# A change to a kernel

A Trainium2 kernel in raw Bass for eight cores. Each change is traced through the code before it is run; then its result is given, and at the end why.

## The inputs

From the reference program:

~~~python
kernel_name = 'mk_adj_preln_d2_adj_r2_8a7747'
~~~

The reference program's inputs, by name, type and shape, before any split over the cores:

~~~text
x: float32 [1354, 128]
adj: float32 [1354, 1354]
L0_gnn_weight: float32 [128, 128]
L0_gnn_bias: float32 [128]
L1_gnn_Wq: float32 [1024, 128]
L1_gnn_Wk: float32 [1024, 128]
L1_gnn_Wv: float32 [1024, 128]
L1_gnn_Wo: float32 [128, 1024]
~~~

## The kernel

This version passes the check below. Parts that the changes do not touch are left out, as marked.

~~~python
import struct
import concourse.bass as bass
from concourse import mybir
from contextlib import ExitStack
F32 = mybir.dt.float32
F16 = mybir.dt.float16
ALU = mybir.AluOpType
ACT = mybir.ActivationFunctionType
AX_X = mybir.AxisListType.X
N, D, H = 1354, 128, 8
P = 128
CORES = 8
C = D * H
HEADS = D // CORES
EXTRA = 96
TILES = -(-N // P)
FULL = N // TILES
ROWS = FULL + 1
LASTROW = FULL * TILES
PADN = TILES * P
ROWPAD = TILES * ROWS
LEADROWS = 11
OUTROWS = 170
MINE = 182
HALF = MINE // 2
BLOCKS = [(0, HALF), (HALF, MINE - 1 - HALF)]
STREAM = (MINE - 1) * D
OBLOCKS = OUTROWS + 1
FIRST_ROWS = 36
STORES = [(0, 0, FIRST_ROWS), (0, FIRST_ROWS, BLOCKS[0][1] - FIRST_ROWS), (1, 0, BLOCKS[1][1])]
Z = 4
ZW = D // Z
LN_EPS = 1e-5
LOWEST = -3e38
MIN_NORM = 1e-15
MAX_NORM = 1.0 - 0.004
ARTANH_CLIP = 1.0 - 2.0 ** -23
ARTANH_MAX_NORM = 3.1063029
SCALE = float(D) ** -0.5
BANK = 512
PAIRS = 512
POOLW_QUIET = 520
EDGES = (0, BANK, N - BANK, N)
EXP_COLS = [(a, b - a) for a, b in zip(EDGES, EDGES[1:])]
SUMW = 339
SUM_COLS = [(c * SUMW, min(SUMW, N - c * SUMW)) for c in range(4)]
SLOTS = 3
LAST_BLOCK, EDGE = divmod(D + (HEADS - 1) * N, D)
LAST_COLS = [(max(0, g * SLOTS * D - EDGE), min(N, (g + 1) * SLOTS * D - EDGE)) for g in range(4)]
LEAST_SUM = 1e-37
TWO_ONES = struct.unpack("<f", struct.pack("<2e", 1.0, 1.0))[0]
EXTRA_TILES = [(0, 5), (5, 10), (10, TILES)]
VROW = H + 1
LEAD = 4
EXPS_AFTER = ((6,), (2, 5, 6))
MAXIMA_AFTER = ((4,), (1, 3, 4))
EXTRA_TURN = 3
GROUPS = (0, P // 2)
SPLIT_ROWS = 4 * H
MAX_ROWS = SPLIT_ROWS + 1
SCORE_ROWS = SPLIT_ROWS + 2
WARM = (4, 2, 9, 8, 2, 0, 1)
LAG = 4
QUARTER = BANK // D
ROW_BANKS = [(b, QUARTER * b, min(QUARTER, TILES - QUARTER * b)) for b in range(-(-TILES // QUARTER))]
LAST_LAG = 2
QUIET = (HEADS - 1) * TILES - LEAD
OUT_ROWS = [HALF, LAST_BLOCK - HALF]
def stream_at(h):
    return LEADROWS * D + (h - 1) * N
def queries(h):
    return (0, N) if h else (N - EXTRA, EXTRA)
def order_of_maxima():
    order = [(h, s) for h in range(1, HEADS + 1) for s in range(TILES)]
    return order[:EXTRA_TURN] + [(0, 0)] + order[EXTRA_TURN:]
def max_tiles(h):
    return TILES if h else 1
def weighed_before(h):
    return len(EXTRA_TILES) + (h - 1) * TILES if h else 0
def parts_before(h):
    return len(EXTRA_TILES) + (h - 1) * 2 * TILES if h else 0
def lag_at(g):
    return max(LAST_LAG, LAG - max(0, g - QUIET + 1))
def sums_beside(h, i):
    g = (h - 1) * TILES + i
    return [(1 + n // TILES, n % TILES) for n in range(max(0, g - lag_at(g - 1)), g - lag_at(g) + 1)]
def sums_before(h):
    return 1 + (h - 1) * TILES if h else 0
def build_block(nc, x, x_mine, adj_t, adj_mine, w0_t, bias, carry, wqk, wv, wo, earlier, out):
    ctx = ExitStack()
    with ctx:
        def sb(name, shape, dt=F32):
            return ctx.enter_context(nc.sbuf_tensor(name, shape, dt))
        def ps(name, shape):
            return ctx.enter_context(nc.psum_tensor(name, shape, F32))
        def sem(name):
            return ctx.enter_context(nc.semaphore(name))
        q_split = nc.dram_tensor("q_split", (2 * H, STREAM), F16, kind="Internal").ap()
        k_split = nc.dram_tensor("k_split", (2 * H, STREAM), F16, kind="Internal").ap()
        pair_split = nc.dram_tensor("pair_split", (2 * H, STREAM // 2), F16, kind="Internal").ap()
        v_rows = nc.dram_tensor("v_rows", (STREAM, VROW), F32, kind="Internal").ap()
        o_cols = nc.dram_tensor("o_cols", (VROW, OBLOCKS * D), F32, kind="Internal").ap()
# ... lines 103 to 108 left out
        def in_ring(words):
            ring_at[0] += words
            return ring[:, ring_at[0] - words:ring_at[0]]
# ... lines 112 to 116 left out
        w0_sb = in_ring(D + 1)
        wqk_sb = in_ring(2 * C).rearrange("p (w h j) -> p w h j", w=2, h=H)
        wv_sb = in_ring(C)
        stage_words = 2 * H * D + H * D // 2
        stage = []
# ... lines 122 to 124 left out
        x_rows = sb("x_rows", [P, TILES, D])
        bias_b = sb("bias_b", [P, D])
# ... lines 127 to 130 left out
        stat = sb("stat", [P, len(stat_names), TILES + 1])
        at_stat = {name: i for i, name in enumerate(stat_names)}
        mine_x = sb("mine_x", [P, 2, D])
        mine_sup = sb("mine_sup", [P, 2, D])
        mine_relu = sb("mine_relu", [P, 2, D])
# ... lines 136 to 144 left out
        v_stage = [sb(f"v_stage{k}", [P, D * VROW]) for k in range(2)]
# ... lines 146 to 156 left out
        wpair_sb = sb("wpair_sb", [P, H, D // 2])
# ... lines 158 to 161 left out
        pair_ops = [sb(f"pair_ops{b}", [P, PAIRS], F16) for b in range(3)]
# ... lines 163 to 172 left out
        o_t = sb("o_t", [P, H, MINE])
# ... lines 174 to 178 left out
        y_ps = [s_ps[:, 2, 0:D], t_ps[:, 1, 0:D]]
        max_banks = [(a[:, 0, 0:PAIRS], a[:, 1, 0:PAIRS], a[:, 2, 0:N - 2 * PAIRS]) for a in (s_ps, t_ps)]
        pair_ps = t_ps[:, 0:2, :].rearrange("p b c -> p (b c)")
        third_ps = [t_ps[:, 2, :], s_ps[:, 3, :]]
        proj_bank = [t_ps[:, b, :] for b in range(3)] + [o_ps[:]] + [s_ps[:, b, :] for b in range(3)]
        dot_ps = o_ps[:, 0:TILES]
        adj_ps = s_ps[:, 3, :]
        x_loaded, w0_loaded, bias_loaded, w_loaded = sem("x_loaded"), sem("w0_loaded"), sem("bias_loaded"), sem("w_loaded")
        adj_loaded = [sem(f"adj_loaded{i}") for i in range(3)]
        adj_mine_loaded, mine_loaded, wo_loaded = sem("adj_mine_loaded"), sem("mine_loaded"), sem("wo_loaded")
        ident_set, pads_set, ones_set, o_pads_set = sem("ident_set"), sem("pads_set"), sem("ones_set"), sem("o_pads_set")
        stat_set, dve_step = sem("stat_set"), sem("dve_step")
        stat_ready, stat_done, scaled = sem("stat_ready"), sem("stat_done"), sem("scaled")
        rows_ready, rows_turned, rows_t_ready = sem("rows_ready"), sem("rows_turned"), sem("rows_t_ready")
        own_squared, mine_ready, mine_turned, kept_ready, blocks_ready = sem("own_squared"), sem("mine_ready"), sem("mine_turned"), sem("kept_ready"), sem("blocks_ready")
        w0_ready, mx_ready, mx_squared, dots_ready = sem("w0_ready"), sem("mx_ready"), sem("mx_squared"), sem("dots_ready")
        xt_ready, xt_last, sup_ready, support_ready = sem("xt_ready"), sem("xt_last"), sem("sup_ready"), sem("support_ready")
        adj_max_ready, top_turned, top_found, top_spread, adj_shift_ready = sem("adj_max_ready"), sem("top_turned"), sem("top_found"), sem("top_spread"), sem("adj_shift_ready")
        top_max_ready, key_bias_ready, wpair_ready, table_loaded = sem("top_max_ready"), sem("key_bias_ready"), sem("wpair_ready"), sem("table_loaded")
        e_ready = sem("e_ready")
        proj_done, high_done, low_done = sem("proj_done"), sem("high_done"), sem("low_done")
        qk_stored = [sem(f"qk_stored{i}") for i in range(len(STORES))]
        v_stored = [sem(f"v_stored{i}") for i in range(len(STORES))]
        ops_loaded = [sem(f"ops_loaded{b}") for b in range(3)]
        v_loaded = [sem(f"v_loaded{b}") for b in range(2)]
        neg_max_placed = [sem(f"neg_max_placed{b}") for b in range(2)]
        diff_ready, relu_ready = sem("diff_ready"), sem("relu_ready")
        singles_ready, singles_maxed = sem("singles_ready"), sem("singles_maxed")
        evens_ready, pairs_maxed = sem("evens_ready"), sem("pairs_maxed")
        neg_max_ready = sem("neg_max_ready")
        shifted_ready, exp_done = sem("shifted_ready"), sem("exp_done")
# ... lines 210 to 216 left out
        PADS = 3 * 5 + 4
        def ops_of(h):
            return 8 * 16 * (h // 3 + 1)
        def placed_of(h):
            return 32 * (h // 2 + 1)
        def stored_of(h):
            return 64 * (h // 2 + 1) - (48 if h % 2 == 0 else 0)
        def after_tile(h, i):
            ahead, s = h + 1 + (i + LEAD) // TILES, (i + LEAD) % TILES
            return (ahead, s) if ahead <= HEADS else None
        def max_ps(m):
            first = m <= TILES
            return max_banks[m % 2 if first else 0], 2 if first or m == TILES + 1 else 1
        def pool_queries(h, i):
            return EDGES[2] if after_tile(h, i) else POOLW_QUIET
        def tile_before(h, i):
            g = (h - 1) * TILES + i - 1
            return (1 + g // TILES, g % TILES) if g >= 0 else None
        def pairs_beside(h, i):
            before = tile_before(h, i)
            return after_tile(*before) if before else None
        def sided_before(h, i):
            return max(0, (h - 1) * TILES + i - QUIET)
        MAXIMA = order_of_maxima()
        TURN = {tile: m for m, tile in enumerate(MAXIMA)}
        FIRST_MAXIMA = MAXIMA[:1 + TILES + LEAD]
        @block.sync
        def _(sp):
            sp.dma_start(x_rows[:], x.rearrange("(p t) d -> p t d", t=TILES)).then_inc(x_loaded, 16)
            sp.dma_start(w0_sb[:, 0:D], w0_t).then_inc(w0_loaded, 16)
            sp.dma_start(bias_b[:], bias.to_broadcast([P, D])).then_inc(bias_loaded, 16)
            sp.dma_start(adj_mine_sb, adj_mine.rearrange("(p t) r -> p t r", t=TILES)).then_inc(adj_mine_loaded, 16)
            sp.dma_start(mine_x[0:HALF, :, :], x_mine.rearrange("(s p) d -> p s d", s=2)).then_inc(mine_loaded, 16)
            sp.dma_start(carry_sb[:], carry.to_broadcast([P, 2 * Z])).then_inc(mine_loaded, 16)
            sp.dma_start(wqk_sb, wqk.rearrange("p (w h j) -> p w h j", w=2, h=H)).then_inc(w_loaded, 16)
            sp.dma_start(wv_sb, wv).then_inc(w_loaded, 16)
            for i, (t0, t1) in enumerate(((0, 4), (4, 8), (8, TILES))):
                sp.dma_start(adj[:, t0:t1, :], adj_t.rearrange("(p t) n -> p t n", t=TILES)[:, t0:t1, :]).then_inc(adj_loaded[i], 16)
            sp.dma_start(wo_sb[:], wo.rearrange("p (h d) -> p h d", h=H)).then_inc(wo_loaded, 16)
            sp.dma_start(earlier_sb[:], earlier).then_inc(wo_loaded, 16)
            def load_operands(h):
                b, first = h % 3, stream_at(h)
                u0, n = queries(h)
                q_src = q_split[:, first + u0:first + u0 + n].unsqueeze(1).to_broadcast([2 * H, 2, n])
                for g in GROUPS:
                    sp.dma_start(q_ops[b][g:g + SPLIT_ROWS, 0:n], q_src).then_inc(ops_loaded[b], 16)
                for r in (0, 2 * H):
                    sp.dma_start(pair_ops[b][r:r + 2 * H, :], pair_split[:, first // 2:first // 2 + PAIRS]).then_inc(ops_loaded[b], 16)
                for g in GROUPS:
                    for r in (g, g + 2 * H):
                        sp.dma_start(k_ops[b][r:r + 2 * H, 0:N], k_split[:, first:first + N]).then_inc(ops_loaded[b], 16)
            def load_v(h):
                b, first = h % 2, stream_at(h)
                src = v_rows[first:first + LASTROW, :].rearrange("(p t) c -> p (t c)", t=TILES)
                sp.dma_start(v_sb[b][0:FULL, :], src).then_inc(v_loaded[b], 16)
                sp.dma_start(v_sb[b][FULL:ROWS, 0:VROW], v_rows[first + LASTROW:first + N, :]).then_inc(v_loaded[b], 16)
            def place_neg_max(h):
                b, q = h % 2, q_ops[h % 3]
                for g in GROUPS:
                    row = slice(g + MAX_ROWS, g + SCORE_ROWS)
                    if h:
                        sp.dma_start(q[row, 0:ROWS * TILES], neg_max[b][0:ROWS, :]).then_inc(neg_max_placed[b], 16)
                    else:
                        sp.dma_start(q[row, 0:EXTRA], neg_max[b][0:EXTRA, 0:1]).then_inc(neg_max_placed[b], 16)
            def store_sums(h):
                b = h % 2
                if h:
                    for c, (c0, w) in enumerate(SUM_COLS):
                        at = D + (h - 1) * N + c0
                        sp.dma_start(o_cols[:, at:at + w], o_sb[32 * c:32 * c + VROW, 0:w]).then_inc(sums_stored[b], 16)
                else:
                    sp.dma_start(o_cols[:, D - EXTRA:D], o_sb[0:VROW, 0:EXTRA]).then_inc(sums_stored[b], 16)
            v_by_row = v_rows.rearrange("(r j) c -> r (j c)", j=D)
            def store_qk(i):
                k, p0, n = STORES[i]
                r0 = BLOCKS[k][0] + p0
                for w, (arr, width) in enumerate(((q_split, D), (k_split, D), (pair_split, D // 2))):
                    sp.wait_ge(low_done, 5 * k + min(2 * w + 2, 5))
                    sp.dma_start(arr[:, r0 * width:(r0 + n) * width].rearrange("r (p j) -> p r j", j=width),
                                 stage[k][w][p0:p0 + n, :, :]).then_inc(qk_stored[i], 16)
            def store_v(i):
                k, p0, n = STORES[i]
                r0 = BLOCKS[k][0] + p0
                sp.wait_ge(high_done, 7 * (k + 1))
                sp.dma_start(v_by_row[r0:r0 + n, :], v_stage[k][p0:p0 + n, :]).then_inc(v_stored[i], 16)
            store_qk(0)
            sp.wait_ge(qk_stored[0], 48)
            load_operands(1)
            load_operands(0)
            store_v(0)
            load_operands(2)
            sp.wait_ge(v_stored[0], 16)
            for h in range(2):
                load_v(h)
            for i in (1, 2):
                store_qk(i)
                store_v(i)
            for h in range(2):
                sp.wait_ge(neg_max_ready, h + 1)
                place_neg_max(h)
            for i in (1, 2):
                sp.wait_ge(qk_stored[i], 48)
                sp.wait_ge(v_stored[i], 16)
            for h in range(1, HEADS + 1):
                sp.wait_ge(shifted_ready, parts_before(h))
                if h + 2 <= HEADS:
                    load_operands(h + 2)
                if h + 1 <= HEADS:
                    sp.wait_ge(tile_summed, sums_before(h))
                    load_v(h + 1)
                sp.wait_ge(sums_copied, h)
# ... lines 328 to 332 left out
                if h == HEADS - 1:
                    sp.wait_ge(o_pads_set, 1)
                    for early in (HEADS - 4, HEADS - 3):
                        sp.wait_ge(sums_stored[early % 2], stored_of(early))
                    sp.dma_start(o_rows[0][0:1, :, D - EXTRA:D], blocks[0:1, :, D - EXTRA:D]).then_inc(o_early, 16)
                    sp.dma_start(o_rows[0][1:HALF, :, :], blocks[1:HALF, :, :]).then_inc(o_early, 16)
                elif h == HEADS:
                    c0, w = SUM_COLS[3]
                    sp.dma_start(o_edge[:], o_sb[96:96 + VROW, w - EDGE:w]).then_inc(edge_placed, 16)
                    for early in (HEADS - 2, HEADS - 1):
                        sp.wait_ge(sums_stored[early % 2], stored_of(early))
# ... lines 344 to 348 left out
            sp.wait_ge(out_stored, 32)
        @block.gpsimd
        def _(pool):
            nc.gpsimd.memset(ident[:], 0.0).then_inc(ident_set, 1)
            pool.wait_ge(ident_set, 1)
            nc.gpsimd.affine_select(out=ident[:], in_=ident[:], compare_op=ALU.not_equal, fill=1.0,
                                    base=0, pattern=[[-1, P]], channel_multiplier=1).then_inc(ident_set, 1)
            pool.wait_ge(ident_set, 2)
            nc.gpsimd.memset(o_rows[0][:], 1.0).then_inc(o_pads_set, 1)
            nc.gpsimd.memset(stat[:], 1.0).then_inc(stat_set, 1)
            for k in range(2):
                nc.gpsimd.memset(v_stage[k][:], 1.0).then_inc(ones_set, 1)
            pool.wait_ge(ones_set, 2)
            nc.gpsimd.memset(ones_row[:], 1.0).then_inc(ones_set, 1)
            pool.wait_ge(ones_set, 3)
            pads = [buf[:, N:PADN] for buf in k_ops] + [buf[:].bitcast(F32) for buf in q_ops + pair_ops] + [buf[:] for buf in v_sb + part_max]
            for part in pads:
                nc.gpsimd.memset(part, 0.0).then_inc(pads_set, 1)
            for i, g in enumerate(GROUPS):
                pool.wait_ge(pads_set, len(pads) + 3 * i)
                for buf in k_ops:
                    nc.gpsimd.memset(buf[g + SPLIT_ROWS:g + 2 * SPLIT_ROWS, 0:N].bitcast(F32), TWO_ONES).then_inc(pads_set, 1)
            pool.wait_ge(pads_set, PADS)
            nc.gpsimd.memset(o_t[:], 0.0).then_inc(o_pads_set, 1)
            pool.wait_ge(w_loaded, 32)
            nc.gpsimd.tensor_tensor(wpair_sb[:], wqk_sb[:, 1, :, 1::2], wqk_sb[:, 1, :, 0::2], ALU.subtract).then_inc(wpair_ready, 1)
            tt = nc.gpsimd.tensor_tensor
            A = slice(0, ROWS)
            for t in range(TILES):
                pool.wait_ge(adj_max_ready, t + 1)
                nc.gpsimd.tensor_scalar(adj_shift[A, t:t + 1], adj_max[A, t:t + 1], -2.0, None, ALU.mult).then_inc(adj_shift_ready, 1)
            pool.wait_ge(e_ready, TILES)
            for h in range(1, HEADS + 1):
                for t in range(TILES):
                    pool.wait_ge(exp_done, parts_before(h) + 2 * t + 1)
                    cols = slice(0, pool_queries(h, t))
                    tt(probs[t][A, cols], probs[t][A, cols], adj[A, t, cols], ALU.mult).then_inc(pool_probs, 1)
        A = slice(0, ROWS)
        M = slice(0, HALF)
        def st(name, n=TILES):
            return stat[A, at_stat[name], 0:n]
        def own(name):
            return own_stat[M, at_own[name], :]
        B = TILES + 1
        def bank_of(k, c):
            return proj_bank[c if k == 0 else c % 4]
        def high_rows(c):
            r, n = 4 * (c % 2), 4 if c < 4 else H
            return slice(r, r + n) if c < 2 else slice(2 * r, 2 * (r + n), 2)
        def low_rows(c):
            r, n = 4 * (c % 2), 4 if c < 4 else H
            return slice(H + r, H + r + n) if c < 2 else slice(2 * r + 1, 2 * (r + n), 2)
        y2 = stat[A, at_stat["x2"], TILES:B]
        k_bias = stat[A, at_stat["a"], TILES:B]
        @block.scalar
        def _(act):
            asked = [0]
            def answer(dst, src, func):
                asked[0] += 1
                act.wait_ge(stat_ready, asked[0])
                nc.scalar.activation(dst, src, func).then_inc(stat_done, 1)
            def load_table(func):
                act.wait_ge(ones_set, 3)
                nc.scalar.activation(table_scratch[:], ones_row[0:1, 0:1], func).then_inc(table_loaded, 1)
            def exp_adj(t):
                act.wait_ge(adj_shift_ready, t + 1)
                nc.scalar.activation(adj[A, t, :], adj[A, t, :], ACT.Exp, bias=adj_shift[A, t:t + 1], scale=2.0).then_inc(e_ready, 1)
            for b, t0, n in ROW_BANKS:
                act.wait_ge(rows_turned, b + 1)
                nc.scalar.activation(rows_t[:, t0:t0 + n, :], s_ps[:, b, 0:n * D].rearrange("p (t r) -> p t r", r=D)[:, :, 0:ROWS],
                                     ACT.Relu).then_inc(rows_t_ready, 1)
            answer(stat[A, at_stat["sd"]:at_stat["sd"] + 2, 0:TILES], stat[A, at_stat["var"]:at_stat["var"] + 2, 0:TILES], ACT.Sqrt)
            answer(st("ln"), st("ln_arg"), ACT.Ln)
            for b, t0, n in ROW_BANKS:
                act.wait_ge(mx_ready, b + 1)
                nc.scalar.activation(square[A, t0:t0 + n, :], t_ps[A, b, 0:n * D].rearrange("p (t d) -> p t d", d=D),
                                     ACT.Square).then_inc(mx_squared, 1)
                if b == 0:
                    load_table(ACT.Sqrt)
            answer(st("mn", B), st("ms", B), ACT.Sqrt)
            answer(st("th", B), st("arg", B), ACT.Tanh)
            answer(st("n1"), st("s"), ACT.Sqrt)
            answer(st("ln"), st("ln_arg"), ACT.Ln)
            b, t0, n = ROW_BANKS[-1]
            act.wait_ge(scaled, 1)
            for i in range(n):
                nc.scalar.activation(xt[A, t0 + i, 0:D], t_ps[A, b, i * D:(i + 1) * D], ACT.Copy,
                                     scale=stat[A, at_stat["c1"], t0 + i:t0 + i + 1]).then_inc(xt_last, 1)
            load_table(ACT.Sqrt)
            act.wait_ge(table_loaded, 2)
            for s in range(2):
                act.wait_ge(sup_ready, s + 1)
                nc.scalar.activation(mine_sq[M, s, :], mine_sup[M, s, :], ACT.Square,
                                     accum_out=own_stat[M, at_own["un2"], s:s + 1]).then_inc(own_squared, 1)
            act.wait_ge(own_squared, 2)
            answer(own_stat[M, at_own["un"]:at_own["un"] + 2, :], own_stat[M, at_own["un2"]:at_own["un2"] + 2, :], ACT.Sqrt)
            answer(own("th"), own("rn"), ACT.Tanh)
            answer(own("un"), own("un2"), ACT.Sqrt)
            load_table(ACT.Exp)
            act.wait_ge(mine_turned, 1)
            act.wait_ge(mine_loaded, 32)
            for z in range(1, Z):
                nc.scalar.activation(block_t[:, z, :].rearrange("p (s r) -> p s r", s=2),
                                     s_ps[:, 2, 0:2 * D].rearrange("p (s r) -> p s r", r=D)[:, :, 0:HALF], ACT.Relu,
                                     scale=carry_sb[:, Z + z:Z + z + 1]).then_inc(kept_ready, 1)
            def high_part(k, c):
                n = BLOCKS[k][1]
                act.wait_ge(proj_done, 7 * k + c + 1)
                src = bank_of(k, c)[0:n, :]
                if c < 5:
                    w = c // 2
                    dst = stage[k][w][0:n, high_rows(c), :]
                    src = src.rearrange("p (h j) -> p h j", j=D if c < 4 else D // 2)
                else:
                    dst = v_stage[k][0:n, (c - 5) * 64 * VROW:(c - 4) * 64 * VROW].rearrange("p (j k) -> p j k", k=VROW)[:, :, 0:H]
                    src = src.rearrange("p (j k) -> p j k", k=H)
                nc.scalar.activation(dst, src, ACT.Copy).then_inc(high_done, 1)
            def relu_diff(h, s):
                m = TURN[h, s]
                act.wait_ge(diff_ready, m + 1)
                if m >= 2:
                    act.wait_ge(pairs_maxed, m - 1)
                nc.scalar.activation(diff[m % 2][:], max_ps(m)[0][0], ACT.Relu).then_inc(relu_ready, 1)
            act.wait_ge(ones_set, 2)
            exps = [0]
            def next_exp():
                if exps[0] < TILES:
                    exp_adj(exps[0])
                    exps[0] += 1
# ... lines 478 to 482 left out
            def copy_sums(h):
                act.wait_ge(tile_summed, sums_before(h + 1))
                if h >= 1:
                    act.wait_ge(sums_stored[(h - 1) % 2], stored_of(h - 1))
                nc.scalar.activation(o_sb[:], o_ps[:, 0:SUMW], ACT.Copy).then_inc(sums_copied, 1)
            def copy_turned(i):
                act.wait_ge(o_pads_set, 2)
                act.wait_ge(wo_loaded, 32)
                act.wait_ge(o_turned, i + 1)
                n, at = OUT_ROWS[i], LEADROWS + i * HALF
                nc.scalar.activation(o_t[:, :, at:at + n], turn_ps[:, :, 0:n], ACT.Copy, scale=earlier_sb[:, 1:2]).then_inc(o_t_low, 1)
            for u, (h, s) in enumerate(FIRST_MAXIMA):
                relu_diff(h, s)
                if u < TILES:
                    next_exp()
                if u == TILES + 1:
                    for i in range(len(STORES)):
                        act.wait_ge(qk_stored[i], 48)
                    act.wait_ge(key_bias_ready, 1)
                    for c, (t0, t1) in enumerate(EXTRA_TILES):
                        act.wait_ge(shifted_ready, c + 1)
                        for t in range(t0, t1):
                            ins = nc.scalar.activation(probs_extra[A, t, :], t_ps[A, c, (t - t0) * EXTRA:(t - t0 + 1) * EXTRA],
                                                       ACT.Exp, bias=key_bias[A, t:t + 1], scale=SCALE)
                        ins.then_inc(exp_done, 1)
            for h in range(1, HEADS + 1):
                for i in range(TILES):
                    if h >= 2:
                        act.wait_ge(tile_summed, sums_before(h - 1) + i + 1)
                    elif i == TILES - 1:
                        act.wait_ge(tile_summed, 1)
                    if i == (LAG if h < HEADS else LAST_LAG):
                        copy_sums(h - 1)
                    act.wait_ge(shifted_ready, parts_before(h) + 2 * i + 1)
                    nc.scalar.activation(probs[i][A, 0:EDGES[2]], pair_ps[A, 0:EDGES[2]], ACT.Exp,
                                         bias=key_bias[A, i:i + 1], scale=SCALE).then_inc(exp_done, 1)
                    if after_tile(h, i):
                        relu_diff(*after_tile(h, i))
                    act.wait_ge(shifted_ready, parts_before(h) + 2 * i + 2)
                    third = third_ps[(h * TILES + i) % 2][A, 0:EXP_COLS[2][1]]
                    nc.scalar.activation(third, third, ACT.Exp, bias=key_bias[A, i:i + 1], scale=SCALE).then_inc(exp_done, 1)
                    if (h, i) == (HEADS, 4):
                        copy_turned(0)
            copy_turned(1)
            act.wait_ge(tile_summed, sums_before(HEADS + 1))
            act.wait_ge(edge_added, 1)
            nc.scalar.activation(o_last[:], o_ps[:, 0:SLOTS * D], ACT.Copy).then_inc(sums_copied, 1)
        @block.vector
        def _(dve):
            steps = [0]
            asked = [0]
            def link(ins):
                steps[0] += 1
                ins.then_inc(dve_step, 1)
                dve.wait_ge(dve_step, steps[0])
            def ask(ins):
                asked[0] += 1
                ins.then_inc(stat_ready, 1)
            def answered():
                dve.wait_ge(stat_done, asked[0])
            tt, ts, stt = nc.vector.tensor_tensor, nc.vector.tensor_scalar, nc.vector.scalar_tensor_tensor
            recip = nc.vector.reciprocal
            link(nc.vector.memset(o_ps[:], 0.0))
            dve.wait_ge(stat_set, 1)
            dve.wait_ge(x_loaded, 16)
            for t in range(TILES):
                ins = nc.vector.bn_stats(row_stats[A, t, :], x_rows[A, t, :])
            link(ins)
            link(tt(st("mean2"), row_stats[A, :, 1], row_stats[A, :, 4], ALU.add))
            for b, t0, n in ROW_BANKS:
                stt(out=centred[A, t0:t0 + n, :], in0=st("mean2")[:, t0:t0 + n].unsqueeze(2).to_broadcast([ROWS, n, D]), scalar=-0.5,
                    in1=x_rows[A, t0:t0 + n, :], op0=ALU.mult, op1=ALU.add).then_inc(rows_ready, 1)
            link(tt(st("diff"), row_stats[A, :, 1], row_stats[A, :, 4], ALU.subtract))
            link(tt(st("m2"), row_stats[A, :, 2], row_stats[A, :, 5], ALU.add))
            link(stt(out=st("diff"), in0=st("diff"), scalar=D / 4.0, in1=st("diff"), op0=ALU.mult, op1=ALU.mult))
            link(tt(st("m2"), st("m2"), st("diff"), ALU.add))
            link(ts(st("var"), st("m2"), 1.0 / D, LN_EPS, ALU.mult, ALU.add))
            dve.wait_ge(rows_ready, len(ROW_BANKS))
            for t in range(TILES):
                ins = stt(out=square[A, t, :], in0=centred[A, t, :], scalar=0.0, in1=centred[A, t, :], op0=ALU.max, op1=ALU.mult,
                          accum_out=stat[A, at_stat["hs"], t:t + 1])
            ask(ins)
            dve.wait_ge(w0_loaded, 16)
            dve.wait_ge(bias_loaded, 16)
            stt(out=x_rows[:, 0, :], in0=w0_sb[:, 0:D], scalar=1.0, in1=bias_b[:], op0=ALU.mult, op1=ALU.mult,
                accum_out=w0_sb[:, D:D + 1]).then_inc(w0_ready, 1)
            link(stt(out=x_rows[A, 1, :], in0=bias_b[A, :], scalar=1.0, in1=bias_b[A, :], op0=ALU.mult, op1=ALU.mult,
                     accum_out=stat[A, at_stat["ms"], TILES:B]))
            def artanh_parts(norm):
                ts(st("poly"), st("z"), -1.0, 1.0, ALU.mult, ALU.add)
                tt(st("z2"), st("z"), st("z"), ALU.mult)
                ts(st("below"), st("z"), 0.1, None, ALU.is_lt)
                link(recip(st("rn"), norm))
                recip(st("inv"), st("poly"))
                ts(st("series"), st("z2"), 1.0 / 7, 1.0 / 5, ALU.mult, ALU.add)
                ts(st("half"), st("below"), -0.5, 0.5, ALU.mult, ALU.add)
                link(tt(st("near"), st("z"), st("rn"), ALU.mult))
                ask(stt(out=st("ln_arg"), in0=st("z"), scalar=1.0, in1=st("inv"), op0=ALU.add, op1=ALU.mult))
                tt(st("series"), st("series"), st("z2"), ALU.mult)
                tt(st("near"), st("near"), st("below"), ALU.mult)
                link(tt(st("far"), st("half"), st("rn"), ALU.mult))
                link(stt(out=st("series"), in0=st("series"), scalar=1.0 / 3, in1=st("z2"), op0=ALU.add, op1=ALU.mult))
                link(stt(out=st("near"), in0=st("series"), scalar=1.0, in1=st("near"), op0=ALU.add, op1=ALU.mult))
            answered()
            link(recip(st("r"), st("sd")))
# ... lines 588 to 629 left out
            answered()
            tt(st("e2"), st("e2"), st("ln"), ALU.mult)
            link(tt(st("e1"), st("e1"), st("ln"), ALU.mult))
            tt(st("c1"), st("e1"), st("g1"), ALU.add).then_inc(scaled, 1)
            tt(xt[A, :, D], st("e2"), st("g2"), ALU.add).then_inc(xt_ready, 1)
            dve.wait_ge(scaled, 1)
            for b, t0, n in ROW_BANKS[:-1]:
                tt(xt[A, t0:t0 + n, 0:D], t_ps[A, b, 0:n * D].rearrange("p (t d) -> p t d", d=D),
                   st("c1")[:, t0:t0 + n].unsqueeze(2).to_broadcast([ROWS, n, D]), ALU.mult).then_inc(xt_ready, 1)
            def adj_maximum(t):
                dve.wait_ge(adj_loaded[t // 4], 16)
                nc.vector.reduce_max(adj_max[A, t:t + 1], adj[A, t, :], AX_X).then_inc(adj_max_ready, 1)
            tiles_maxed = [0]
            def next_maximum():
                if tiles_maxed[0] < TILES:
                    adj_maximum(tiles_maxed[0])
                    tiles_maxed[0] += 1
            dve.wait_ge(mine_loaded, 32)
            dve.wait_ge(support_ready, 1)
            link(nc.vector.tensor_copy(own("w"), s_ps[M, 0:2, D]))
            for s in range(2):
                stt(out=mine_sup[M, s, :], in0=bias_b[M, :], scalar=own("w")[:, s:s + 1], in1=s_ps[M, s, 0:D],
                    op0=ALU.mult, op1=ALU.add).then_inc(sup_ready, 1)
            for s in range(2):
                dve.wait_ge(sup_ready, s + 1)
                ins = stt(out=mine_h[M, s, :], in0=mine_sup[M, s, :], scalar=0.0, in1=mine_sup[M, s, :], op0=ALU.max, op1=ALU.mult,
                          accum_out=own_stat[M, at_own["rs2"], s:s + 1])
            ask(ins)
            link(ts(mine_relu[M], mine_sup[M], 0.0, None, ALU.max))
            next_maximum()
            answered()
            link(ts(own("un"), own("un"), MIN_NORM, None, ALU.max))
            link(recip(own("f1"), own("un")))
            link(stt(out=own("f1"), in0=own("un"), scalar=ARTANH_MAX_NORM, in1=own("f1"), op0=ALU.min, op1=ALU.mult))
            link(tt(own("rn"), own("f1"), own("rs"), ALU.mult))
            ask(ts(own("rn"), own("rn"), MIN_NORM, None, ALU.max))
            dve.wait_ge(stat_ready, asked[0])
            link(recip(own("gain"), own("rn")))
            link(tt(own("gain"), own("gain"), own("f1"), ALU.mult))
            next_maximum()
            answered()
            link(stt(out=own("coef"), in0=own("th"), scalar=MAX_NORM, in1=own("gain"), op0=ALU.min, op1=ALU.mult))
            for s in range(2):
                ins = stt(out=mine_x[M, s, :], in0=mine_relu[M, s, :], scalar=own("coef")[:, s:s + 1], in1=mine_x[M, s, :],
                          op0=ALU.mult, op1=ALU.add)
            link(ins)
            for s in range(2):
                ins = nc.vector.bn_stats(mine_stats[M, s, :], mine_x[M, s, :])
            link(ins)
# ... lines 679 to 684 left out
            for s in range(2):
                ts(mine_h[M, s, :], mine_x[M, s, :], own_mv[M, s, 0:1], own("r")[:, s:s + 1], ALU.subtract, ALU.mult).then_inc(mine_ready, 1)
            dve.wait_ge(mine_turned, 1)
            link(ts(block_t[:, 0, :].rearrange("p (s r) -> p s r", s=2),
# ... lines 689 to 694 left out
            def low_part(k, c):
                n = BLOCKS[k][1]
                dve.wait_ge(high_done, 7 * k + c + 1)
                part = stage[k][c // 2]
                tt(part[0:n, low_rows(c), :], bank_of(k, c)[0:n, :].rearrange("p (h j) -> p h j", j=D if c < 4 else D // 2),
                   part[0:n, high_rows(c), :], ALU.subtract).then_inc(low_done, 1)
            next_maximum()
            for k in range(2):
# ... lines 703 to 706 left out
            def single_maximum(h, s):
                m = TURN[h, s]
                dve.wait_ge(singles_ready, m + 1)
                nc.vector.reduce_max(part_max[h % 2][:, s, 1:2], max_ps(m)[0][2], AX_X).then_inc(singles_maxed, 1)
            def pair_maximum(h, s):
                m = TURN[h, s]
                dve.wait_ge(evens_ready, m + 1)
                dve.wait_ge(relu_ready, m + 1)
                nc.vector.memset(gate[:, m % 4:m % 4 + 1], 0.0)
                d = diff[m % 2][:]
                nc.vector.tensor_tensor_reduce(out=d, in0=max_ps(m)[0][1], in1=d, scale=1.0, scalar=LOWEST, op0=ALU.add, op1=ALU.max,
                                               accum_out=part_max[h % 2][:, s, 0:1]).then_inc(pairs_maxed, 1)
            def join_parts(h):
                b, n = h % 2, max_tiles(h)
                dve.wait_ge(singles_maxed, TURN[h, n - 1] + 1)
                dve.wait_ge(pairs_maxed, TURN[h, n - 1] + 1)
                if h >= 2:
                    dve.wait_ge(neg_max_placed[b], placed_of(h - 2))
                nc.vector.tensor_reduce(neg_max[b][:, 0:n], part_max[b][:, 0:n, :], AX_X, ALU.max, negate=True).then_inc(neg_max_ready, 1)
            def side_product(h, t):
                dve.wait_ge(exp_done, parts_before(h) + 2 * t + 1)
                cols = slice(POOLW_QUIET, N - BANK)
                tt(probs[t][A, cols], probs[t][A, cols], adj[A, t, cols], ALU.mult).then_inc(side_probs, 1)
            def third_product(h, t):
                dve.wait_ge(exp_done, parts_before(h) + 2 * (t + 1))
                c0, w = EXP_COLS[2]
                tt(probs[t][A, c0:c0 + w], third_ps[(h * TILES + t) % 2][A, 0:w], adj[A, t, c0:c0 + w], ALU.mult).then_inc(vec_probs, 1)
            def recip_sums(i):
                dve.wait_ge(o_loaded if i else o_early, 16 if i else 32)
                n = OUT_ROWS[i]
                recip(recip_sum[0:n, i, :], o_rows[i][0:n, H, :]).then_inc(recip_ready, 1)
            def normalise(i):
                dve.wait_ge(recip_ready, i + 1)
                n = OUT_ROWS[i]
                part = o_rows[i][0:n, 0:H, :]
                tt(part, part, recip_sum[0:n, i, :].unsqueeze(1).to_broadcast([n, H, D]), ALU.mult).then_inc(normed, 1)
            def copy_turned(i):
                dve.wait_ge(o_t_low, i + 1)
                n, at = OUT_ROWS[i], LEADROWS + i * HALF - 1
                stt(out=o_t[:, :, at:at + n], in0=turn_ps[:, :, 0:n], scalar=earlier_sb[:, 0:1], in1=o_t[:, :, at:at + n],
                    op0=ALU.mult, op1=ALU.add).then_inc(o_t_high, 1)
            def add_residual(i):
                dve.wait_ge(y_ready, i + 1)
                tt(y_rows[M, i, :], mine_x[M, i, :], y_ps[i][M, :], ALU.add).then_inc(y_added, 1)
# ... lines 751 to 765 left out
            join_parts(1)
            def first_lead(first, last):
                for h, s in FIRST_MAXIMA[first:last]:
                    single_maximum(h, s)
                    pair_maximum(h, s)
# ... lines 771 to 809 left out
            part = o_t[:, :, at - 1:at - 1 + 4 * SLOTS]
            stt(out=part, in0=last_normed[:], scalar=earlier_sb[:, 0:1], in1=part, op0=ALU.mult, op1=ALU.add).then_inc(last_placed, 1)
            add_residual(1)
        @block.tensor
        def _(pe):
            mm = nc.tensor.matmul
            def warm(n):
                for i in range(n):
                    mm(adj_ps, ident[:], o_rows[0][:].rearrange("p c j -> p (c j)")[:, 0:BANK], start=True, stop=True)
            pe.wait_ge(ident_set, 2)
            pe.wait_ge(o_pads_set, 1)
            warm(WARM[0])
            for b, t0, n in ROW_BANKS:
# ... lines 823 to 826 left out
            warm(WARM[1])
            pe.wait_ge(w0_ready, 1)
            for b, t0, n in ROW_BANKS:
                pe.wait_ge(rows_t_ready, b + 1)
# ... lines 831 to 838 left out
            for b, t0, n in ROW_BANKS:
                if b < len(ROW_BANKS) - 1:
                    pe.wait_ge(xt_ready, b + 2)
                else:
                    pe.wait_ge(xt_last, n)
# ... lines 844 to 856 left out
            pe.wait_ge(blocks_ready, 1)
            pe.wait_ge(w_loaded, 32)
            pe.wait_ge(wpair_ready, 1)
            for k, (r0, n) in enumerate(BLOCKS):
                for c in range(7):
# ... lines 862 to 876 left out
            def max_queries(h, s, g):
                rows = slice(g, g + MAX_ROWS)
                return q_ops[h % 3][rows, s::TILES] if h else q_ops[0][rows, 0:P]
            def diff_scores(h, s):
                m = TURN[h, s]
                if s == 0:
                    pe.wait_ge(ops_loaded[h % 3], ops_of(h))
                (diff_ps, _, _), ago = max_ps(m)
                if m >= ago:
                    pe.wait_ge(relu_ready, m - ago + 1)
                else:
                    pe.wait_ge(low_done, 5 * (m + 1))
                    pe.wait_ge(high_done, 7 * (m + 1))
                mm(diff_ps, max_queries(h, s, GROUPS[0]), pair_ops[h % 3][0:MAX_ROWS, :], start=True, stop=True).then_inc(diff_ready, 1)
            def single_scores(h, s):
                m = TURN[h, s]
                (_, _, single_ps), ago = max_ps(m)
                if m >= ago:
                    pe.wait_ge(singles_maxed, m - ago + 1)
                mm(single_ps, max_queries(h, s, GROUPS[0]), k_ops[h % 3][0:MAX_ROWS, 2 * PAIRS:N], start=True, stop=True).then_inc(singles_ready, 1)
            def even_scores(h, s):
                m = TURN[h, s]
                (_, even_ps, _), ago = max_ps(m)
                if m >= ago:
                    pe.wait_ge(pairs_maxed, m - ago + 1)
                g = GROUPS[1]
                mm(even_ps, max_queries(h, s, g), k_ops[h % 3][g:g + MAX_ROWS, 0:2 * PAIRS:2], start=True, stop=True).then_inc(evens_ready, 1)
            def shifted_third(h, t, c):
                b = h % 2
                if t == 0 and c == 0:
                    pe.wait_ge(neg_max_placed[b], placed_of(h))
                if c == 0:
                    pe.wait_ge(exp_done, len(EXTRA_TILES) if h == 1 and t == 0 else parts_before(h) + 2 * t - 1)
                elif c == 2 and (h > 1 or t >= 2):
                    pe.wait_ge(vec_probs, weighed_before(h) + t - 1)
# ... lines 912 to 931 left out
            def extra_scores():
                pe.wait_ge(relu_ready, 1 + TILES)
                pe.wait_ge(singles_maxed, 1 + TILES)
                pe.wait_ge(pairs_maxed, 1 + TILES)
                pe.wait_ge(low_done, 5 * len(BLOCKS))
                pe.wait_ge(high_done, 7 * len(BLOCKS))
                pe.wait_ge(neg_max_placed[0], placed_of(0))
                for c, (t0, t1) in enumerate(EXTRA_TILES):
                    for t in range(t0, t1):
                        ins = mm(t_ps[:, c, (t - t0) * EXTRA:(t - t0 + 1) * EXTRA], k_ops[0][0:SCORE_ROWS, t::TILES], q_ops[0][0:SCORE_ROWS, 0:EXTRA],
                                 start=True, stop=True)
                    ins.then_inc(shifted_ready, 1)
            def extra_sum(c):
                if c == 0:
                    pe.wait_ge(v_loaded[0], 32)
                pe.wait_ge(vec_probs, c + 1)
                for t in range(*EXTRA_TILES[c]):
                    ins = mm(o_ps[0:VROW, 0:EXTRA], v_sb[0][0:ROWS, t * VROW:(t + 1) * VROW], probs_extra[0:ROWS, t, :],
                             start=t == 0, stop=t == TILES - 1)
                if c == len(EXTRA_TILES) - 1:
                    ins.then_inc(tile_summed, 1)
            def turn_sums(i):
                pe.wait_ge(normed, i + 1)
                if i:
                    pe.wait_ge(o_t_low, i)
                    pe.wait_ge(o_t_high, i)
                n = OUT_ROWS[i]
                for h in range(H):
                    ins = nc.tensor.transpose(turn_ps[:, h, 0:n], o_rows[i][0:n, h, :], ident[0:n, 0:n])
                ins.then_inc(o_turned, 1)
            def weigh_output(i, first, last):
                pe.wait_ge(wo_loaded, 32)
                pe.wait_ge(o_t_low, i + 1)
                pe.wait_ge(o_t_high, i + 1)
                for h in range(first, last):
                    ins = mm(y_ps[i][0:HALF, :], o_t[:, h, i * HALF:(i + 1) * HALF], wo_sb[:, h, :], start=h == 0, stop=h == H - 1)
                if last == H:
                    ins.then_inc(y_ready, 1)
            pe.wait_ge(pads_set, PADS)
            for u, (h, s) in enumerate(FIRST_MAXIMA):
# ... lines 972 to 985 left out
                elif u == 6:
                    pe.wait_ge(ones_set, 3)
                    pe.wait_ge(top_found, 1)
                    mm(adj_ps[:, P:P + 1], ones_row[:], top_one[:], start=True, stop=True).then_inc(top_spread, 1)
# ... lines 990 to 1014 left out
            pe.wait_ge(edge_placed, 16)
            mm(o_ps[0:VROW, 0:EDGE], ident[0:VROW, 0:VROW], o_edge[:], start=True, stop=True).then_inc(edge_added, 1)
            pe.wait_ge(exp_done, parts_before(HEADS + 1))
            pe.wait_ge(sums_copied, HEADS + 1)
# ... lines 1019 to 1023 left out
def kernel(x, adj, L0_gnn_weight, L0_gnn_bias, L1_gnn_Wq, L1_gnn_Wk, L1_gnn_Wv, L1_gnn_Wo):
# ... lines 1025 to 1032 left out
    def by_head(w):
        return np.asarray(w).reshape(D, H, D).transpose(2, 1, 0)
# ... lines 1035 to 1056 left out
    args = [nc.dram_tensor(n, a.shape, F32, kind="ExternalInput").ap() for n, a in in_maps[0].items()]
    out = nc.dram_tensor("out", (OUTROWS, D), F32, kind="ExternalOutput").ap()
# ... lines 1059 to 1063 left out
~~~

## The check

Each version is built for the chip and then run in the instruction-level simulator with its race detector on. The run must end, and the outputs must be finite and agree with the reference within bounds. A version can fail by a data race, a semaphore race, a deadlock, NaN or inf, wrong values, a read of memory that it has not written, or a refusal by the build. The simulator fills memory that was never written with NaN and refuses most reads of bytes that still belong to an earlier tile.

## Change 1, to the kernel above

~~~diff
--- before.py
+++ after.py
@@ -54,6 +54,7 @@
 LEAD = 4
 EXPS_AFTER = ((6,), (2, 5, 6))
 MAXIMA_AFTER = ((4,), (1, 3, 4))
+EARLY_MAXIMA = 3
 EXTRA_TURN = 3
 GROUPS = (0, P // 2)
 SPLIT_ROWS = 4 * H
@@ -197,7 +198,7 @@
         top_max_ready, key_bias_ready, wpair_ready, table_loaded = sem("top_max_ready"), sem("key_bias_ready"), sem("wpair_ready"), sem("table_loaded")
         e_ready = sem("e_ready")
         proj_done, high_done, low_done = sem("proj_done"), sem("high_done"), sem("low_done")
-        qk_stored = [sem(f"qk_stored{i}") for i in range(len(STORES))]
+        qk_stored = [[sem(f"qk_stored{i}_{w}") for w in range(3)] for i in range(len(STORES))]
         v_stored = [sem(f"v_stored{i}") for i in range(len(STORES))]
         ops_loaded = [sem(f"ops_loaded{b}") for b in range(3)]
         v_loaded = [sem(f"v_loaded{b}") for b in range(2)]
@@ -258,13 +259,19 @@
                 b, first = h % 3, stream_at(h)
                 u0, n = queries(h)
                 q_src = q_split[:, first + u0:first + u0 + n].unsqueeze(1).to_broadcast([2 * H, 2, n])
+                if h == 1:
+                    sp.wait_ge(qk_stored[0][0], 16)
                 for g in GROUPS:
                     sp.dma_start(q_ops[b][g:g + SPLIT_ROWS, 0:n], q_src).then_inc(ops_loaded[b], 16)
-                for r in (0, 2 * H):
-                    sp.dma_start(pair_ops[b][r:r + 2 * H, :], pair_split[:, first // 2:first // 2 + PAIRS]).then_inc(ops_loaded[b], 16)
+                if h == 1:
+                    sp.wait_ge(qk_stored[0][1], 16)
                 for g in GROUPS:
                     for r in (g, g + 2 * H):
                         sp.dma_start(k_ops[b][r:r + 2 * H, 0:N], k_split[:, first:first + N]).then_inc(ops_loaded[b], 16)
+                if h == 1:
+                    sp.wait_ge(qk_stored[0][2], 16)
+                for r in (0, 2 * H):
+                    sp.dma_start(pair_ops[b][r:r + 2 * H, :], pair_split[:, first // 2:first // 2 + PAIRS]).then_inc(ops_loaded[b], 16)
             def load_v(h):
                 b, first = h % 2, stream_at(h)
                 src = v_rows[first:first + LASTROW, :].rearrange("(p t) c -> p (t c)", t=TILES)
@@ -293,14 +300,13 @@
                 for w, (arr, width) in enumerate(((q_split, D), (k_split, D), (pair_split, D // 2))):
                     sp.wait_ge(low_done, 5 * k + min(2 * w + 2, 5))
                     sp.dma_start(arr[:, r0 * width:(r0 + n) * width].rearrange("r (p j) -> p r j", j=width),
-                                 stage[k][w][p0:p0 + n, :, :]).then_inc(qk_stored[i], 16)
+                                 stage[k][w][p0:p0 + n, :, :]).then_inc(qk_stored[i][w], 16)
             def store_v(i):
                 k, p0, n = STORES[i]
                 r0 = BLOCKS[k][0] + p0
                 sp.wait_ge(high_done, 7 * (k + 1))
                 sp.dma_start(v_by_row[r0:r0 + n, :], v_stage[k][p0:p0 + n, :]).then_inc(v_stored[i], 16)
             store_qk(0)
-            sp.wait_ge(qk_stored[0], 48)
             load_operands(1)
             load_operands(0)
             store_v(0)
@@ -315,7 +321,8 @@
                 sp.wait_ge(neg_max_ready, h + 1)
                 place_neg_max(h)
             for i in (1, 2):
-                sp.wait_ge(qk_stored[i], 48)
+                for w in range(3):
+                    sp.wait_ge(qk_stored[i][w], 16)
                 sp.wait_ge(v_stored[i], 16)
             for h in range(1, HEADS + 1):
                 sp.wait_ge(shifted_ready, parts_before(h))
@@ -357,26 +364,28 @@
             nc.gpsimd.memset(o_rows[0][:], 1.0).then_inc(o_pads_set, 1)
             nc.gpsimd.memset(stat[:], 1.0).then_inc(stat_set, 1)
             for k in range(2):
-                nc.gpsimd.memset(v_stage[k][:], 1.0).then_inc(ones_set, 1)
+                nc.gpsimd.memset(v_stage[k][:].rearrange("p (j k) -> p j k", k=VROW)[:, :, H], 1.0).then_inc(ones_set, 1)
             pool.wait_ge(ones_set, 2)
             nc.gpsimd.memset(ones_row[:], 1.0).then_inc(ones_set, 1)
             pool.wait_ge(ones_set, 3)
             pads = [buf[:, N:PADN] for buf in k_ops] + [buf[:].bitcast(F32) for buf in q_ops + pair_ops] + [buf[:] for buf in v_sb + part_max]
             for part in pads:
                 nc.gpsimd.memset(part, 0.0).then_inc(pads_set, 1)
+            pool.wait_ge(xt_ready, len(ROW_BANKS))
+            pool.wait_ge(w_loaded, 32)
+            nc.gpsimd.tensor_tensor(wpair_sb[:], wqk_sb[:, 1, :, 1::2], wqk_sb[:, 1, :, 0::2], ALU.subtract).then_inc(wpair_ready, 1)
+            pool.wait_ge(wpair_ready, 1)
             for i, g in enumerate(GROUPS):
                 pool.wait_ge(pads_set, len(pads) + 3 * i)
                 for buf in k_ops:
                     nc.gpsimd.memset(buf[g + SPLIT_ROWS:g + 2 * SPLIT_ROWS, 0:N].bitcast(F32), TWO_ONES).then_inc(pads_set, 1)
             pool.wait_ge(pads_set, PADS)
-            nc.gpsimd.memset(o_t[:], 0.0).then_inc(o_pads_set, 1)
-            pool.wait_ge(w_loaded, 32)
-            nc.gpsimd.tensor_tensor(wpair_sb[:], wqk_sb[:, 1, :, 1::2], wqk_sb[:, 1, :, 0::2], ALU.subtract).then_inc(wpair_ready, 1)
             tt = nc.gpsimd.tensor_tensor
             A = slice(0, ROWS)
             for t in range(TILES):
                 pool.wait_ge(adj_max_ready, t + 1)
                 nc.gpsimd.tensor_scalar(adj_shift[A, t:t + 1], adj_max[A, t:t + 1], -2.0, None, ALU.mult).then_inc(adj_shift_ready, 1)
+            nc.gpsimd.memset(o_t[:], 0.0).then_inc(o_pads_set, 1)
             pool.wait_ge(e_ready, TILES)
             for h in range(1, HEADS + 1):
                 for t in range(TILES):
@@ -418,12 +427,15 @@
                 nc.scalar.activation(rows_t[:, t0:t0 + n, :], s_ps[:, b, 0:n * D].rearrange("p (t r) -> p t r", r=D)[:, :, 0:ROWS],
                                      ACT.Relu).then_inc(rows_t_ready, 1)
             answer(stat[A, at_stat["sd"]:at_stat["sd"] + 2, 0:TILES], stat[A, at_stat["var"]:at_stat["var"] + 2, 0:TILES], ACT.Sqrt)
-            answer(st("ln"), st("ln_arg"), ACT.Ln)
-            for b, t0, n in ROW_BANKS:
+            def square_bank(b, t0, n):
                 act.wait_ge(mx_ready, b + 1)
                 nc.scalar.activation(square[A, t0:t0 + n, :], t_ps[A, b, 0:n * D].rearrange("p (t d) -> p t d", d=D),
                                      ACT.Square).then_inc(mx_squared, 1)
-                if b == 0:
+            square_bank(*ROW_BANKS[0])
+            answer(st("ln"), st("ln_arg"), ACT.Ln)
+            for bank in ROW_BANKS[1:]:
+                square_bank(*bank)
+                if bank[0] == 1:
                     load_table(ACT.Sqrt)
             answer(st("mn", B), st("ms", B), ACT.Sqrt)
             answer(st("th", B), st("arg", B), ACT.Tanh)
@@ -497,7 +509,8 @@
                     next_exp()
                 if u == TILES + 1:
                     for i in range(len(STORES)):
-                        act.wait_ge(qk_stored[i], 48)
+                        for w in range(3):
+                            act.wait_ge(qk_stored[i][w], 16)
                     act.wait_ge(key_bias_ready, 1)
                     for c, (t0, t1) in enumerate(EXTRA_TILES):
                         act.wait_ge(shifted_ready, c + 1)
@@ -552,6 +565,12 @@
             for b, t0, n in ROW_BANKS:
                 stt(out=centred[A, t0:t0 + n, :], in0=st("mean2")[:, t0:t0 + n].unsqueeze(2).to_broadcast([ROWS, n, D]), scalar=-0.5,
                     in1=x_rows[A, t0:t0 + n, :], op0=ALU.mult, op1=ALU.add).then_inc(rows_ready, 1)
+            dve.wait_ge(w0_loaded, 16)
+            dve.wait_ge(bias_loaded, 16)
+            stt(out=mine_relu[:, 0, :], in0=w0_sb[:, 0:D], scalar=1.0, in1=bias_b[:], op0=ALU.mult, op1=ALU.mult,
+                accum_out=w0_sb[:, D:D + 1]).then_inc(w0_ready, 1)
+            link(stt(out=mine_relu[A, 1, :], in0=bias_b[A, :], scalar=1.0, in1=bias_b[A, :], op0=ALU.mult, op1=ALU.mult,
+                     accum_out=stat[A, at_stat["ms"], TILES:B]))
             link(tt(st("diff"), row_stats[A, :, 1], row_stats[A, :, 4], ALU.subtract))
             link(tt(st("m2"), row_stats[A, :, 2], row_stats[A, :, 5], ALU.add))
             link(stt(out=st("diff"), in0=st("diff"), scalar=D / 4.0, in1=st("diff"), op0=ALU.mult, op1=ALU.mult))
@@ -562,12 +581,6 @@
                 ins = stt(out=square[A, t, :], in0=centred[A, t, :], scalar=0.0, in1=centred[A, t, :], op0=ALU.max, op1=ALU.mult,
                           accum_out=stat[A, at_stat["hs"], t:t + 1])
             ask(ins)
-            dve.wait_ge(w0_loaded, 16)
-            dve.wait_ge(bias_loaded, 16)
-            stt(out=x_rows[:, 0, :], in0=w0_sb[:, 0:D], scalar=1.0, in1=bias_b[:], op0=ALU.mult, op1=ALU.mult,
-                accum_out=w0_sb[:, D:D + 1]).then_inc(w0_ready, 1)
-            link(stt(out=x_rows[A, 1, :], in0=bias_b[A, :], scalar=1.0, in1=bias_b[A, :], op0=ALU.mult, op1=ALU.mult,
-                     accum_out=stat[A, at_stat["ms"], TILES:B]))
             def artanh_parts(norm):
                 ts(st("poly"), st("z"), -1.0, 1.0, ALU.mult, ALU.add)
                 tt(st("z2"), st("z"), st("z"), ALU.mult)
@@ -644,6 +657,8 @@
                 if tiles_maxed[0] < TILES:
                     adj_maximum(tiles_maxed[0])
                     tiles_maxed[0] += 1
+            for t in range(EARLY_MAXIMA):
+                next_maximum()
             dve.wait_ge(mine_loaded, 32)
             dve.wait_ge(support_ready, 1)
             link(nc.vector.tensor_copy(own("w"), s_ps[M, 0:2, D]))
@@ -656,7 +671,6 @@
                           accum_out=own_stat[M, at_own["rs2"], s:s + 1])
             ask(ins)
             link(ts(mine_relu[M], mine_sup[M], 0.0, None, ALU.max))
-            next_maximum()
             answered()
             link(ts(own("un"), own("un"), MIN_NORM, None, ALU.max))
             link(recip(own("f1"), own("un")))
@@ -666,7 +680,6 @@
             dve.wait_ge(stat_ready, asked[0])
             link(recip(own("gain"), own("rn")))
             link(tt(own("gain"), own("gain"), own("f1"), ALU.mult))
-            next_maximum()
             answered()
             link(stt(out=own("coef"), in0=own("th"), scalar=MAX_NORM, in1=own("gain"), op0=ALU.min, op1=ALU.mult))
             for s in range(2):
~~~

### Trace

1. The diff in order.
 - `EARLY_MAXIMA = 3`: a new constant.
 - `qk_stored`: three semaphores become nine, indexed `[i][w]`.
 - `load_operands`: three waits for `h == 1`, and the k loads now precede the pair loads.
 - `store_qk`: increments `qk_stored[i][w]`. The wait for 48 is removed, and the later waits are split.
 - Pool: the `v_stage` memset is narrowed to column H. `wpair` moves ahead of the `TWO_ONES` memsets, behind `xt_ready >= 3`, with a self wait. The `o_t` memset moves behind the `adj_shift` loop.
 - Scalar: `square_bank` 0 goes before the Ln answer, and the table load goes after bank 1.
 - Scalar wait on `qk_stored`: split into nine.
 - Vector: the w0 and bias dot products move earlier, with scratch output in `mine_relu` in place of `x_rows`.
 - Vector: three early `next_maximum` calls are added and two later ones removed.

2. `qk_stored`: each `[i][w]` receives exactly one DMA of 16, and each wait asks for 16, so no different increment can satisfy it. For `h == 1`, q is read after `[0][0]`, k after `[0][1]` and pairs after `[0][2]`. The stream starts at 11*128 = 1408 and the load ends at 2762, while store 0 covers 36*128 = 4608. `load_operands(0)` starts at 54 and `load_operands(2)` ends at 2762+1354 = 4116. Both follow all three waits on SP. `load_operands(3)` ends at 5470 and comes after the waits for i = 1, 2. DRAM read-after-write is closed.

3. `ops_loaded`: 2 q + 2 pair + 4 k = 8 DMAs = 128, which is the step of `ops_of`. Only the order within the eight changes, and PE waits for the full count. Six extra semaphores on top of roughly a hundred named ones stay under the 256 on the core, of which some are reserved.

4. Is a stage buffer or ring region reused too soon? Scalar waits for all nine before the first write of `probs_extra`, the same coverage as three waits for 48. SP waits for i = 1, 2 before the head loop and for i = 0 inside `load_operands(1)`. The reuse guard is equal in strength.

5. `v_stage` memset: the view `p (j k) -> p j k` with k = 9 selects index 8, i.e. 128 elements of stride 9. The other columns come from `high_part`: c = 5 writes j 0..63 and c = 6 writes j 64..127, columns 0:H, rows 0:91 or 0:90. `store_v` reads rows 0:36, 36:91 and 0:90, all inside. It waits for `high_done` 7 or 14, and Scalar waited `ones_set >= 2` before those writes, so column 8 is ordered too. Every stored byte has a writer.

6. Pool order is the sharpest place. SP writes `q_ops`, `k_ops`, `pair_ops` and `v_sb` with no `pads_set` wait. Its order behind the memsets runs `wpair_ready` -> PE -> `proj_done` -> `high_done`/`low_done` -> SP. Formerly `wpair` followed `pool.wait_ge(pads_set, PADS)`. Now the `TWO_ONES` memsets may still run during the loads. With SPLIT_ROWS = 32 they touch rows 32:64 and 96:128 of `k_ops`. The k loads write rows 0:16, 16:32, 64:80 and 80:96. The rows are disjoint, so no race arises there.

7. The thirteen first pads (3 + 6 + 4) do overlap the loads: `q_ops` is zeroed whole. Are they complete when `wpair_ready` fires? There is no explicit `pads_set` wait before `wpair`. The Trainium skill's GPSIMD reference states that each core starts the next instruction only after its own share of the current one, and that an instruction completes when all eight cores are done. `wpair_sb` spans 128 partitions, so all eight cores take part, and each has finished its pads shares first. The completion of `wpair` therefore implies the pads. That the detector accepts ordered Pool completions is also suggested by `adj_shift_ready`, whose increments are met by partial counts with no self wait. Closed, with the residue that this order is implicit.

8. PE reads row 32 of each group and the padded columns. `pe.wait_ge(pads_set, PADS)` stands before the first maxima: 13 + 6 = 19 = 3*5 + 4. `part_max` is written by Vector only after `singles_ready`, behind that wait. Holds.

9. Pool's new wait: `xt_ready` gets 1 from the column-D sum plus 2 from `ROW_BANKS[:-1]`, reaching 3 = `len(ROW_BANKS)`. What leads to it needs `stat_set`, `ident_set` 2, `o_pads_set` 1 and `ones_set` 3, all issued earlier on Pool. PE needs `wpair_ready` only before the projections and `pads_set` later still. No cycle. `wpair` also waits for `w_loaded` 32, so its operands are present, and they are SBUF, legal for Pool.

10. `o_t` memset: its increment is the second of `o_pads_set`. The waits for 1 (SP, PE) concern `o_rows`, the first increment. The wait for 2 is in Scalar's `copy_turned`, near the end of the last head. The memset needs only `adj_max_ready` 11 and precedes the product loop, so the zeros precede every printed write of `o_t`.

11. Scalar reordering: `square` is also written by Vector's `hs` loop. The first `answer` waits `stat_ready >= 1`, attached to the last of those eleven instructions, and `square_bank(0)` follows it. The write-after-write is still ordered. `mx_ready` 1 needs `rows_t_ready` 1, done earlier on Scalar, and `w0_ready`, now earlier on Vector and independent of Ln. The printed PE lines show no wait on a Vector answer there; the inner lines 831 to 838 are left out. Scalar reads `t_ps` bank 0 while PE writes banks 1 and 2: separate banks. Requests keep the order Sqrt, Ln, Sqrt. `bank[0] == 1` occurs once, so `table_loaded` still reaches 2 where it is awaited.

12. Vector move: the inputs have `w0_loaded` and `bias_loaded` waits, and `stat_set` was awaited before. The output `mine_relu[:, 0, :]` is [128, 128], inside [P, 2, D]. Its scratch is overwritten by `ts(mine_relu[M], ...)` long after the `link` on the second product, and is read only on M afterwards. `x_rows` is no longer overwritten, which avoids a hazard with `centred` at the new place. `stat` ms column 11 is not touched by the intervening var and hs steps. The `steps` and `asked` counters follow the new order on their own.

13. Early maxima: t = 0, 1, 2 all use `adj_loaded[0]`, a DMA that SP issues without a wait. The calls are bounded by `tiles_maxed < TILES`, and after the two removals the running total is one higher at every later point, so 11 is still reached. Scalar's in-place `exp_adj(t)` waits for `adj_shift_ready`, which follows `adj_max_ready` t+1: the maximum reads raw values first.

14. Weighing: every examined hazard closes. The riskiest access is SP's DMA into `q_ops` after Pool's zeroing, now ordered only through `...ALU.subtract).then_inc(wpair_ready, 1)` and Pool's in-order completion across all eight cores. The left-out regions of `stat` arithmetic and ring layout are a small remainder. The forecast is a pass.

Verdict before the run: it passes the check (chance of passing: 82 in 100).

### Result

The version passed the check. It also gave the right result on a Trainium2 chip.

## Why change 1 passed

A near version failed with a data race:

~~~text
RaceCondition: Serialization hazard (Pool instruction with Q7 core 2 writing SBUF partitions 32-47 then Pool instruction with Q7 core 0 writing SBUF partitions 32-47): the earlier instruction is Pool instruction #26 and engine Pool is only synchronized with Pool instructions through #25 when the current instruction issues; two Q7 cores both reading, or both writing, the same 16 SBUF partitions at the same time can corrupt data and hang the Pool engine (seen on trn2 hardware). Make the Pool engine wait for the earlier instruction's completion before it issues the current one.
Earlier instruction:
[cut]
~~~

From that version to this one:

~~~diff
--- before.py
+++ after.py
@@ -375,4 +375,5 @@
             pool.wait_ge(w_loaded, 32)
             nc.gpsimd.tensor_tensor(wpair_sb[:], wqk_sb[:, 1, :, 1::2], wqk_sb[:, 1, :, 0::2], ALU.subtract).then_inc(wpair_ready, 1)
+            pool.wait_ge(wpair_ready, 1)
             for i, g in enumerate(GROUPS):
                 pool.wait_ge(pads_set, len(pads) + 3 * i)
~~~

The riskiest place is the new Pool neighbourhood. `nc.gpsimd.tensor_tensor(wpair_sb[:], ...)` covers 128 partitions from partition 0, so core 2 writes 32-47. The following `TWO_ONES` memset writes `buf[g + SPLIT_ROWS:g + 2 * SPLIT_ROWS, ...]`. At g = 0 that is 32:64, and cores are counted from the operand's start, so core 0 writes 32-47.

The standing wait asks for `len(pads) + 3 * i` = 13 at i = 0. It covers the pad memsets and says nothing of `wpair`. The added `pool.wait_ge(wpair_ready, 1)` waits for that completion.

The near version differs only by lacking this line. Its message names core 2 then core 0, both writing 32-47, with instruction #26 earlier and Pool synchronized through #25. The operands are cut off, but every earlier Pool instruction that starts at partition 0 is covered by a wait before this memset, except `wpair`, and the one line that differs waits for `wpair` alone: #26 is `wpair`. The buffers differ, so the rule concerns partitions shared by two cores, not bytes. The rule comes from the message.

Before the change, `pool.wait_ge(pads_set, PADS)`, 19 increments, stood between the `TWO_ONES` memsets and the `o_t` memset and `wpair`. What followed `wpair` (`adj_shift`, the products) started at partition 0 again, with the same core map. The second group, starting at 96, is separated from the first by the wait for 16.

The trace in hindsight. The forecast was right, but no step decided the real risk. Step 1 notes "a self wait" and step 9 treats the waits for `xt_ready` and `w_loaded` and never asks what this one protects. Step 6 compared the `TWO_ONES` rows only with SP's loads, and step 14 named another access as riskiest.

Step 7 is false in "The thirteen first pads (3 + 6 + 4) do overlap the loads". Eight do: six `q_ops` and `pair_ops`, two `v_sb`. The `k_ops` pads lie in columns 1354:1408, outside the loads, and `part_max` is not loaded.

Step 13 is false in "one higher at every later point": once capped at `TILES`, both versions stand at 11.

Step 10 is loose in "near the end of the last head": Scalar's first `copy_turned` follows tile 4 of the eleven, at `(h, i) == (HEADS, 4)`. Its wait for `o_pads_set` 2 still orders the zeros first.

Step 7's remark on the detector was a guess; step 11 leaned on left-out lines. The result settles its implicit pad order for the checker.

To carry over. When a Pool instruction is moved next to another whose operand starts at a different partition, map the Q7 cores from each start and check that a completion wait separates the two wherever different cores share 16 partitions, even in different buffers.
